# A change to a kernel

A Trainium2 kernel in raw Bass. Each change is traced through the code before it is run; then its result is given, and at the end why.

## The inputs

From the reference program:

~~~python
kernel_name = 'mk_vit_tower_cls_d2_tok_img1024_r4_108501'
~~~

The reference program's inputs, by name, type and shape:

~~~text
x: float32 [8, 1, 512, 256]
cls_tok: float32 [1, 1, 256]
L0_tok_w_qkv: float32 [768, 256]
L0_tok_b_qkv: float32 [768]
L0_tok_w_out: float32 [256, 256]
L0_tok_b_out: float32 [256]
L0_attn_W_alpha_w: float32 [256, 256]
L0_attn_W_alpha_b: float32 [256]
L0_attn_W_B_w: float32 [256, 256]
L0_attn_W_B_b: float32 [256]
L0_attn_W_C_w: float32 [256, 256]
L0_attn_W_C_b: float32 [256]
L0_attn_D_param: float32 [256]
L0_attn_ln_w: float32 [256]
L0_attn_ln_b: float32 [256]
L0_ffn_w1: float32 [1024, 256]
L0_ffn_conv_w: float32 [1024, 1, 3]
L0_ffn_conv_b: float32 [1024]
L0_ffn_w2: float32 [256, 1024]
L1_attn_W_in: float32 [1024, 256]
L1_attn_conv_w: float32 [512, 1, 4]
L1_attn_conv_b: float32 [512]
L1_attn_A_log: float32 [512, 16]
L1_attn_W_dt: float32 [512, 64]
L1_attn_b_dt: float32 [512]
L1_attn_W_B: float32 [16, 256]
L1_attn_W_C: float32 [16, 256]
L1_attn_W_out: float32 [256, 512]
L1_ffn_w_gate: float32 [1024, 256]
L1_ffn_w_up: float32 [1024, 256]
L1_ffn_w_down: float32 [256, 1024]
~~~

## The kernel

This version passes the check below. Parts that the changes do not touch are left out, as marked.

~~~python
# ... lines 1 to 3 stand in the diff
from concourse import mybir
F32 = mybir.dt.float32
BF16 = mybir.dt.bfloat16
ALU = mybir.AluOpType
ACT = mybir.ActivationFunctionType
AX_X = mybir.AxisListType.X
B, S, D = 8, 512, 256
T = S + 1
P = 128
KT = D // P
H, HD = 16, 16
HG = 4
NG = H // HG
QT = S // P
HID = 1024
HT = HID // P
DI, NS, DTR = 512, 16, 64
DT = DI // P
PAIR = 2
TURNS = B // PAIR
# ... lines 24 to 28 left out
BANK = 512
ROWS_MAX = 6 * HD
KROWS = ROWS_MAX + 2
Q_PARTS = (0, 0, 1, 0, 1, 2)
K_PARTS = (0, 1, 0, 2, 1, 0)
# ... lines 34 to 44 left out
DVE_TILES = 5
POOL_F = (1, 2, 4, 5, 7)
# ... lines 47 to 53 stand in the diff
    mine = [k for k in range(HT) if (k in shared) == (c in shared)]
    return p * len(mine) + mine.index(c) + 1
Q_STEPS = (3, 3, 4, 5)
QK_ORDER = ("q0", "k0", "q1", "k1")
QK_PLACE = (0, 2, 1, 3)
# ... lines 59 to 67 left out
def plan_fills():
    order = []
    def each(*names):
        for p in range(PAIR):
            order.extend((n, p) for n in names)
    def ln(q):
        each(f"mean{q}")
        each(f"var{q}")
    def quantiser(q):
        if q % 2:
            each(f"T{q}", f"I{q}", f"S{q}")
# ... lines 79 to 85 stand in the diff
        order.extend((None, None, ("v0", p), ("v1", p)))
    ln(0)
    each("a0", "a1", "u0", "u1")
    each("c0", "c1")
# ... lines 90 to 101 left out
    order.extend((f"d{c}", 1) for c in range(DT))
    order.extend((f"x{c}", 0) for c in range(DT))
    order.append(("first", 0))
    order.extend(IN_ORDER)
# ... lines 106 to 119 stand in the diff
LAG_ST, LAG_PV = 8, 10
M_TILE = 1
STEPS = HEADS + 5
O_STEP = LAG_PV + H + 3
# ... lines 124 to 147 left out
def plan_units():
    u = []
    for s in range(STEPS):
        for t in range(QT):
            if s < HEADS:
                u.append(("S", s, t))
            if t == M_TILE:
                u.extend(("M", m) for m, (h0, n) in enumerate(MAX_GROUPS) if s == h0 + n)
        if s in (O_STEP, O_STEP + 1):
            u.append(("O", 0, s - O_STEP))
# ... lines 158 to 163 stand in the diff
            return ctx.enter_context(nc.sbuf_tensor(name, shape, dt))
        signals = []
        def signal(name):
            signals.append(ctx.enter_context(nc.semaphore(name)))
            return signals[-1]
        wq = sb("wq", [P, KT, D]); wk = sb("wk", [P, KT, D]); wv = sb("wv", [P, KT, D])
# ... lines 170 to 172 left out
        w1 = sb("w1", [P, KT, HID], BF16); w2 = sb("w2", [P, HT, D], BF16)
# ... lines 174 to 196 left out
        onorm = sb("onorm", [P, NG, S])
        osb = sb("osb", [P, S]); lsum = sb("lsum", [P, S])
        negmax = sb("negmax", [P, 2, HG * QT])
        nm_rows = sb("nm_rows", [HG * QT, 2, P], BF16)
        bcp = sb("bcp", [96, PAIR, T + 1], BF16)
# ... lines 202 to 208 stand in the diff
            o = stacks[rows, h // HG, 0, h % HG:h % HG + n]
            return o if n > 1 else o[:, 0]
        def k_stack(rows, h, n=1):
            o = stacks[rows, h // HG, 1, h % HG:h % HG + n]
            return o if n > 1 else o[:, 0]
# ... lines 214 to 224 stand in the diff
                return big[:, o:o + HT * T].rearrange("p (c t) -> p c t", c=HT)
            return big[:, o:o + HT * (T + 1)].rearrange("p (c t) -> p c t", c=HT)[:, :, 1:T + 1]
        def padded(p, c):
            o = p * 2 * W8 + c * (T + 1)
# ... lines 229 to 278 left out
        def decay_pe(k):
            o = 6 * W4 + (1 + k % 2) * S
            return big[:, o:o + S]
        psum = ctx.enter_context(nc.psum_tensor("psum", [P, 8 * BANK], F32))
        def slot(name, p, rows=P):
# ... lines 284 to 289 stand in the diff
        def chunk(name, p, c):
            s, _ = FILLS[name, p]
            bank = psum[:, s * 2 * BANK:s * 2 * BANK + len(CHUNKS) * P].rearrange("p (c m) -> p c m", m=P)
# ... lines 293 to 313 left out
        turn_start = ctx.enter_context(nc.semaphore("turn_start"))
        pe_done, act_done, dve_done, pool_done = (
            ctx.enter_context(nc.semaphore(f"{n}_done")) for n in ("pe", "act", "dve", "pool"))
        weights_in = ctx.enter_context(nc.semaphore("weights_in"))
        raw_in = [ctx.enter_context(nc.semaphore(f"raw_in{n}")) for n in range(5)]
        qk_weights_in = ctx.enter_context(nc.semaphore("qk_weights_in"))
        wtot_full = ctx.enter_context(nc.semaphore("wtot_full"))
        setup_pool = ctx.enter_context(nc.semaphore("setup_pool"))
        setup_dve = ctx.enter_context(nc.semaphore("setup_dve"))
# ... lines 323 to 332 stand in the diff
        pads = signal("pads")
        parts_stored = signal("parts_stored")
        stacked0 = [signal(f"stacked0{j}") for j in range(NG)]
# ... lines 336 to 354 left out
        affine = signal("affine")
# ... lines 356 to 364 left out
        q_scaled = signal("q_scaled")
        pool_scaled = signal("pool_scaled")
        q_first = signal("q_first")
        q_lifted = signal("q_lifted")
        q_ready = signal("q_ready")
# ... lines 370 to 375 left out
        f_silu = signal("f_silu")
# ... lines 377 to 422 left out
        prod_max = signal("prod_max")
# ... lines 424 to 430 stand in the diff
        n_qk = len(qk_weights) + 1
# ... lines 432 to 438 stand in the diff
        def col(name, k=0):
            return vec[:, VEC[name] + k:VEC[name] + k + 1]
        def q_of(q, p):
            return q * PAIR + p + 1
# ... lines 443 to 448 left out
        def q_inverse(q, p):
# ... lines 450 to 457 stand in the diff
            for q in range(4):
                readers[f"T{q}", p] = (token_max, 2 * q_of(q, p))
                readers[f"I{q}", p] = (rows_copied, 2 * q_of(q, p) - 1)
# ... lines 461 to 469 left out
            for c in range(HT):
# ... lines 471 to 474 left out
                readers[f"U{c}", p] = (prod, HT * p + c + 1)
            for c in range(DT):
                readers[f"x{c}", p] = (m_tap, 3 * (DT * p + c) + 3)
# ... lines 478 to 488 stand in the diff
            def load_x(turn, p):
# ... lines 490 to 530 stand in the diff
                def stack_quarter(j, dst, slots, t0):
                    for n, part in enumerate(slots):
                        sp.dma_start(dst(slice(HD * n, HD * n + HD), HG * j, HG),
                                     heads_of(part, 2 * t0 + j)).then_inc(stacked1[j], 16)
                def stack_max(m):
                    h0, n = MAX_GROUPS[m]
                    sp.wait_ge(unit_free, UNITS["M", m] + 1)
# ... lines 538 to 549 stand in the diff
                            sp.wait_ge(parts_stored, 16)
                        sp.wait_ge(st_full, 2 * HG * m)
# ... lines 552 to 561 stand in the diff
                for done in (pe_done, act_done, dve_done, pool_done):
                    sp.wait_ge(done, i + 1)
                if not last:
                    sp.nop(nofuse=True)
                    sp.sem_clear(signal_range)
                    sp.nop().then_inc(turn_start, 1)
            with sp.Fori(0, TURNS - 1) as i:
                turn(i, False)
            turn(TURNS - 1, True)
            sp.wait_ge(stored, 16 * B)
        @block.tensor
# ... lines 573 to 585 stand in the diff
                    slot_free(name, p)
                    o = slot(name, p, rows)
                    for a, b in ((0, SPLIT), (SPLIT, T)):
                        for n, (lhs, rhs) in enumerate(products):
                            mm = nc.tensor.matmul(o[:, a:b], lhs, rhs[:, a:b], start=(n == 0),
                                                  stop=(n == len(products) - 1))
                    mm.then_inc(full[FILLS[name, p][0]], 1)
# ... lines 593 to 598 left out
                def convolve(p, c):
                    slot_free(f"v{c}c", p)
                    o, f = slot(f"v{c}c", p), padded(p, c)
                    for a, b in ((0, SPLIT), (SPLIT, T)):
                        for k in range(3):
                            mm = nc.tensor.matmul(o[:, a:b], tap(c, k), f[:, a + k:b + k], start=(k == 0), stop=(k == 2))
# ... lines 605 to 619 left out
                def token_maxima(q, pairs=range(PAIR)):
# ... lines 621 to 627 stand in the diff
                        else:
                            pe.wait_ge(absmax_part, q_of(q, p))
                        slot_free(f"T{q}", p)
                        for c, (t0, n) in enumerate(CHUNKS):
                            mm = nc.tensor.transpose(chunk(f"T{q}", p, c)[0:n, :], mid1(p, 6)[:, t0:t0 + n], ident[:, :])
                        mm.then_inc(full[FILLS[f"T{q}", p][0]], 1)
                def token_rows(q, pairs=range(PAIR)):
                    for p in pairs:
                        if f"I{q}_{p}" in WARM:
                            warm(f"I{q}", p, WARM[f"I{q}_{p}"])
                        for name, which, step in (("I", 2, q_inverse(q, p)), ("S", 3, q_step(q, p, Q_STEPS[q]))):
# ... lines 639 to 641 left out
                            for c, (t0, n) in enumerate(CHUNKS):
                                mm = nc.tensor.matmul(o[:, t0:t0 + n], tok[0:n, p, which, c:c + 1].broadcast_to([n, P]),
                                                      ident[0:n, 0:n], start=True, stop=True)
                            mm.then_inc(full[FILLS[f"{name}{q}", p][0]], 1)
                def down_project(f, name, wt):
                    for p in range(PAIR):
                        for c in range(KT):
                            slot_free(f"{name}{c}", p)
                        for tiles in (range(DVE_TILES), range(DVE_TILES, HT)):
# ... lines 651 to 654 left out
                            for c in range(KT):
                                o = slot(f"{name}{c}", p)
                                for a, b in ((0, SPLIT), (SPLIT, T)):
                                    for k in tiles:
                                        mm = nc.tensor.matmul(o[:, a:b], wt[:, k, c * P:(c + 1) * P],
# ... lines 660 to 663 left out
                def heads_product(name, p):
                    slot_free(name, p)
                    wt, c = (wq if name[0] == "q" else wk), int(name[1])
                    for k in range(KT):
                        mm = nc.tensor.matmul(flat_slot(name, p), wt[:, k, c * P:(c + 1) * P], xin[:, p, k],
                                              start=(k == 0), stop=(k == KT - 1))
                    mm.then_inc(full[FILLS[name, p][0]], 1)
                def v_product(p, c):
                    slot_free(f"v{c}", p)
                    o = flat_slot(f"v{c}", p).rearrange("p (t e) -> p t e", t=2)
                    for t in range(2):
                        q0 = (2 * c + t) * P
                        for k in range(KT):
# ... lines 677 to 688 stand in the diff
                                                  k_stack(slice(0, ROWS_MAX), h % H), start=True, stop=True).then_inc(
                                                      unit_full, 1)
                def shifted(h, t):
# ... lines 692 to 699 left out
                    mm = nc.tensor.matmul(st_unit(v)[:, t % 2], k_stack(slice(0, KROWS), h % H)[:, t * P:(t + 1) * P],
# ... lines 701 to 703 left out
                def values(g, t):
# ... lines 705 to 708 left out
                    for j in range(HG):
                        mm = nc.tensor.matmul(pv_bank[32 * j:32 * j + 32, :], vaug[:, g // NG, t, HG * (g % NG) + j],
# ... lines 711 to 713 left out
                def project_group(p, c, g):
                    mm = nc.tensor.matmul(unit(("O", p, c)), wo[:, g, c * P:(c + 1) * P], normed(NG * p + g),
# ... lines 716 to 869 left out
                def project(o, p, c):
                    for k in range(DT):
                        mm = nc.tensor.matmul(o, wout[:, k, c * P:(c + 1) * P], mid4(p, 0)[:, k, 1:T],
# ... lines 873 to 930 left out
                for p in range(PAIR):
                    for n, name in enumerate(GU_ORDER):
                        for part, b in BETWEEN.get(2 * HT * p + n, ()):
                            if part[0] == "T":
                                token_maxima(int(part[1]), (b,))
                            elif part[0] == "I":
                                token_rows(int(part[1]), (b,))
                        if n == 0:
# ... lines 939 to 945 stand in the diff
                keep_busy(flat_slot("y0", 0), WARM_END)
# ... lines 947 to 969 stand in the diff
                return nc.scalar.activation(o, a, func, **kw)
            def load_ln_exp():
                nc.scalar.preload_act_table_set("natural_log_exp_and_others")
# ... lines 973 to 989 stand in the diff
                            wait_full(act, f"{name}{q}", p)
                            run(mid1(p, 8 + n), slot(f"{name}{q}", p), ACT.Copy).then_inc(rows_copied, 1)
                def round_last(q, p):
                    o, y = mid_bf(p, 5, HT)[:, DVE_TILES:], big8(p, 0)[:, DVE_TILES:]
                    act.wait_ge(pool_scaled, PAIR * (q // 2) + p + 1)
                    run(y, y, ACT.Identity, bias=round_bias[:, 0:1]).then_inc(q_lifted, 1)
                    act.wait_ge(q_lifted, PAIR * (q // 2) + p + 1)
                    run(o, y, ACT.Identity, bias=round_bias[:, 1:2]).then_inc(q_ready, 1)
# ... lines 998 to 1008 left out
                def rstd(n, name, row, **kw):
                    for p in range(PAIR):
                        wait_full(act, name, p)
                        run(mid1(p, row), slot(name, p), ACT.Ln, **kw).then_inc(ln_rstd, 1)
# ... lines 1013 to 1026 stand in the diff
                        act.wait_ge(pv_done, h // HG - 1)
                    run(probs[:, h // HG % 2, h % HG, 2 * u:2 * u + 2], st_unit(v), ACT.Exp,
                        scale=HD ** -0.5).then_inc(probs_ready, 1)
                def copy_outputs(r):
# ... lines 1031 to 1033 left out
                    run(osb[:, :], pv_bank, ACT.Copy).then_inc(o_copied, 1)
# ... lines 1035 to 1214 left out
                for s in range(PAIR * HT + 5):
# ... lines 1216 to 1220 left out
                    if s < PAIR * HT and c in POOL_G:
                        wait_full(act, f"G{c}", p)
                        run(big8(p, 0)[:, c], slot(f"G{c}", p), ACT.Copy).then_inc(g_copied, 1)
# ... lines 1224 to 1228 left out
                    if 0 <= p < PAIR:
                        act.wait_ge(prod, HT * p + c + 1)
                        if c >= 3:
# ... lines 1232 to 1252 stand in the diff
            def affine2(o, a, s1, s2, op0, op1=ALU.bypass):
                return V.tensor_scalar(o, a, s1, s2, op0, op1)
# ... lines 1255 to 1268 left out
            for n, raw in enumerate(raws):
                dve.wait_ge(raw_in[n], 16)
                V.tensor_reduce(wsum[:, n:n + 1], raw, AX_X, ALU.add, apply_absolute_value=True).then_inc(setup_dve, 1)
                done += 1
            dve.wait_ge(wtot_full, 1)
            affine2(wscale[:, :], wtot, 1.0 / HID, 1e-5, ALU.mult, ALU.max).then_inc(setup_dve, 1)
            done += 1
            dve.wait_ge(setup_dve, done)
# ... lines 1277 to 1288 stand in the diff
            assert done + 1 == SETUP_DVE
            dve.wait_ge(qk_weights_in, 16 * n_qk)
# ... lines 1291 to 1297 stand in the diff
                    xc = [big_un(p) if q == 3 else mid2(p, 0) for p in range(PAIR)]
                    for p in range(PAIR):
                        wait_full(dve, f"mean{q}", p)
                        V.tensor_tensor(xc[p], stream(p), over_channels(slot(f"mean{q}", p)),
                                        ALU.subtract).then_inc(ln_centered, 1)
# ... lines 1303 to 1351 left out
                def quantise(q, p, a, y, o):
                    dve.wait_ge(rows_copied, 2 * q_of(q, p) - 1)
                    V.tensor_tensor(y, a, over_channels(mid1(p, 8), KT), ALU.mult).then_inc(q_scaled, 1)
                    dve.wait_ge(q_scaled, q_of(q, p))
                    affine2(o, y, ROUND, ROUND, ALU.add, ALU.subtract).then_inc(q_ready, 1)
                def scale_tiles(q, p):
                    n = DVE_TILES
                    dve.wait_ge(rows_copied, 2 * q_of(q, p) - 1)
                    V.tensor_tensor(big8(p, 0)[:, 0:n], big8(p, 1)[:, 0:n], over_channels(mid1(p, 8), n),
                                    ALU.mult).then_inc(q_scaled, 1)
                def round_tiles(q, p):
                    n = DVE_TILES
# ... lines 1364 to 1371 stand in the diff
                            V.tensor_tensor(mid2(p, 2)[:, c], slot(f"{name}{c}", p), mid1(p, 9), ALU.mult).then_inc(
                                res_scaled, 1)
                        for c in range(KT):
# ... lines 1375 to 1394 stand in the diff
                                    flat_slot(f"v{c}", p).rearrange("p (t h e) -> p t h e", t=2, h=H),
                                    bv[:, :].rearrange("p (h e) -> p h e", h=H).unsqueeze(1).broadcast_to(
                                        [P, 2, H, HD]), ALU.add).then_inc(v_ready, 1)
# ... lines 1398 to 1403 left out
                    V.tensor_reduce(negmax[:, m % 2, k:k + 1], unit(("S", h, t)), AX_X, ALU.max,
                                    negate=True).then_inc(unit_free, 1)
# ... lines 1406 to 1434 left out
                for s in range(STEPS):
                    for t in range(QT):
                        if s < HEADS:
                            take_max(s, t)
                        if t == M_TILE:
                            for m, (h0, n) in enumerate(MAX_GROUPS):
# ... lines 1441 to 1447 stand in the diff
                        add_v(1, 1)
                    for r in range(NGRP):
                        if s == V_LAST[r] and r < DVE_NORM:
                            dve.wait_ge(o_copied, r + 1)
                            V.stream_shuffle(lsum[:, :], osb[:, :], mask=SUMS).then_inc(l_shuffled, 1)
# ... lines 1453 to 1679 left out
                for s in range(PAIR * HT + 6):
# ... lines 1681 to 1687 left out
                    if s < PAIR * HT and c not in POOL_G:
                        dve.wait_ge(rows_copied, 2 * q_of(2, p))
                        wait_full(dve, f"G{c}", p)
                        V.tensor_tensor(big8(p, 0)[:, c], slot(f"G{c}", p), mid1(p, 9), ALU.mult).then_inc(g_dve, 1)
# ... lines 1692 to 1699 left out
                        running_max(p, c)
# ... lines 1701 to 1711 stand in the diff
            G.memset(ident[:, :], 0.0).then_inc(setup_pool, 1)
            G.memset(sel[:, :], 0.0).then_inc(setup_pool, 1)
# ... lines 1714 to 1716 left out
            for c in range(3):
                pool.wait_ge(setup_pool, 3 + c)
                G.affine_select(out=sel[:, :], in_=sel[:, :], compare_op=ALU.not_equal, fill=1.0, base=-32 * c,
                                pattern=[[-1, 32]], channel_multiplier=1).then_inc(setup_pool, 1)
            pool.wait_ge(setup_dve, SETUP_DVE)
# ... lines 1722 to 1734 stand in the diff
                    G.tensor_tensor(lsum[:, :], lsum[:, :], r, ALU.mult).then_inc(o_steps, 1)
                    pool.wait_ge(o_steps, 3 * g + 1)
                    G.tensor_scalar(lsum[:, :], lsum[:, :], -1.0, 2.0, ALU.mult, ALU.add).then_inc(o_steps, 1)
                    G.tensor_tensor(r, osb[:, :], r, ALU.mult).then_inc(o_steps, 1)
                    pool.wait_ge(o_steps, 3 * g + 3)
                    G.tensor_tensor(r, r, lsum[:, :], ALU.mult).then_inc(o_normed, 1)
# ... lines 1741 to 1863 left out
~~~

## The check

Each version is built for the chip and then run in the instruction-level simulator with its race detector on. The run must end, and the outputs must be finite and agree with the reference within bounds. A version can fail by a data race, a semaphore race, a deadlock, NaN or inf, wrong values, a read of memory that it has not written, or a refusal by the build. The simulator fills memory that was never written with NaN and refuses most reads of bytes that still belong to an earlier tile.

## Change 1, to the kernel above

~~~diff
--- before.py
+++ after.py
@@ -1,3 +1,4 @@
+from collections import namedtuple
 from contextlib import ExitStack
 import numpy as np
 import concourse.bass as bass
@@ -47,7 +48,7 @@
 POOL_G = (0, 2, 3, 5, 6)
 PE_CONV = (1, 2, 4, 7)
 CONV_LAG = 3
-WARM = {"affine": 20, "T0": 12, "I1_0": 10, "T1_1": 14, "I1_1": 6, "LN3": 8, "T2": 4, "T3_1": 14, "I3_1": 6}
+WARM = {"affine": 20, "T0": 12, "I1_0": 10, "T1_1": 14, "I1_1": 6, "LN3": 8, "T2": 4}
 WARM_O = 4
 WARM_END = 8
 def tile_count(shared, p, c):
@@ -79,7 +80,6 @@
         else:
             each(f"T{q}")
             each(f"I{q}", f"S{q}")
-    order.extend((n, 0) for n in QK_ORDER)
     for a, b in (QK_ORDER[:2], QK_ORDER[2:]):
         order.extend((None, None, (a, 1), (b, 1)))
     for p in range(PAIR):
@@ -106,14 +106,14 @@
     while len(order) % 4 != 2:
         order.append(None)
     order.extend(TAIL_FILLS)
-    quantiser_end = [("T3", 1), ("I3", 1), ("S3", 1)]
-    order.extend(quantiser_end)
-    each("y0", "y1")
+    order.extend([("n0", 0), ("T3", 1), ("n1", 0), ("I3", 1), None, ("S3", 1), None, ("y0", 0), None, ("y1", 0), None, None,
+                  ("y0", 1), None, ("y1", 1)])
     return order
 FILLS = {}
 for _i, _f in enumerate(plan_fills()):
     if _f:
         FILLS[_f] = (_i % 4, sum(1 for _s, _ in FILLS.values() if _s == _i % 4))
+NEXT = [FILLS[f"n{c}", 0][0] for c in range(2)]
 NFILL = [sum(1 for s, _ in FILLS.values() if s == k) for k in range(4)]
 NGRP = PAIR * NG
 HEADS = PAIR * H
@@ -158,6 +158,7 @@
     u += [("O", 1, 0), ("O", 1, 1)]
     return u
 UNITS = {k: i for i, k in enumerate(plan_units())}
+Ahead = namedtuple("Ahead", "full high rest mid low stacked")
 def build(nc, x, w, scratch, out):
     with ExitStack() as ctx:
         def sb(name, shape, dt=F32):
@@ -202,7 +203,9 @@
         big = sb("big", [P, 2 * (2 * HT * T + 16)])
         mid = sb("mid", [P, PAIR * 4 * DT * T])
         probs = big[:, 0:2 * HG * QT * S].rearrange("p (b j k q) -> p b j k q", b=2, j=HG, k=QT)
-        qkf = big[:, 0:PAIR * 4 * S].rearrange("p (b t q) -> p b t q", b=PAIR, t=4)
+        qkf = big[:, 4 * S:2 * 4 * S].rearrange("p (t q) -> p t q", t=4)
+        W8 = HT * T + 8
+        rest0 = [osb[:, :], lsum[:, :]] + [big[:, W8 + 1 + n * S:W8 + 1 + (n + 1) * S] for n in range(2)]
         mb = mid[:, 0:H * S].bitcast(BF16)
         stacks = mb[:, 0:2 * H * S].rearrange("p (j s h q) -> p j s h q", j=NG, s=2, h=HG)
         def q_stack(rows, h, n=1):
@@ -214,11 +217,9 @@
         vaug = mid[:, H * S:H * S + PAIR * QT * H * 32].rearrange("p (b k h e) -> p b k h e", b=PAIR, k=QT, h=H)
         spare_v = [mid[:, H * S + n * S:H * S + n * S + S] for n in range(4)]
         osb2, lsum2 = spare_v[:2]
-        o_ = H * S + PAIR * QT * H * 32
         parts = [t[:, o:o + 3 * 2 * S].bitcast(BF16).rearrange("p (c t q) -> p c t q", c=3, t=4)
-                 for t, o in ((mid, o_), (big, HG * QT * S))]
-        xin = big[:, 2 * HG * QT * S - PAIR * KT * S:2 * HG * QT * S].rearrange("p (b k q) -> p b k q", b=PAIR, k=KT)
-        W8 = HT * T + 8
+                 for t, o in ((big, W8 + 1 + 2 * S), (big, 2 * W8))]
+        xin = onorm[:, :, :].rearrange("p (b k) q -> p b k q", b=PAIR)
         def big8(p, n):
             o = p * 2 * W8 + n * (W8 + 1)
             if n:
@@ -284,6 +285,9 @@
             s, _ = FILLS[name, p]
             o = s * 2 * BANK + BANK - SPLIT
             return psum[0:rows, o:o + T]
+        def ahead_bank(k):
+            o = (2 * NEXT[k // 2] + k % 2) * BANK
+            return psum[:, o:o + BANK]
         def flat_slot(name, p):
             s, _ = FILLS[name, p]
             return psum[:, s * 2 * BANK:s * 2 * BANK + BANK]
@@ -323,10 +327,12 @@
         setup_act = ctx.enter_context(nc.semaphore("setup_act"))
         stored = ctx.enter_context(nc.semaphore("stored"))
         x_in = [ctx.enter_context(nc.semaphore(f"x_in{p}")) for p in range(PAIR)]
+        at_first = Ahead(*[ctx.enter_context(nc.semaphore(f"at_first_{n}")) for n in Ahead._fields])
         n_ln, n_q = 5 * PAIR, 4 * PAIR
         full = [signal(f"slot{k}_full") for k in range(4)]
         qk_high = signal("qk_high")
         qk_rest = signal("qk_rest")
+        ahead = Ahead(*[signal(f"ahead_{n}") for n in Ahead._fields])
         qk_mid = signal("qk_mid")
         qk_low = signal("qk_low")
         v_ready = signal("v_ready")
@@ -424,7 +430,7 @@
         half_max = signal("half_max")
         taps_ready = signal("taps_ready")
         raw_n = KT * HID
-        raws = [big[:, n * raw_n:(n + 1) * raw_n] for n in range(5)]
+        raws = [big[:, o:o + raw_n] for o in (0, raw_n, 2 * W8, 2 * W8 + raw_n, 2 * W8 + 2 * raw_n)]
         CLAMPED = [8 + 5 + 2 + n for n in (3, 5, 7, 9, 10)]
         raw_w = [(w1, "w1"), (w2, "w2"), (wg, "wg"), (wu, "wu"), (wd, "wd")]
         qk_weights = [(wq, "wq"), (wk, "wk")]
@@ -432,7 +438,7 @@
         plain = [(wv, "wv"), (wo, "wo"), (wa, "wa"), (wB, "wB"), (wC, "wC"), (wx, "wx"),
                  (wz, "wz"), (wbc, "wbc"), (wout, "wout")]
         n_plain = len(plain) + 2
-        wtot = psum[:, 7 * BANK:7 * BANK + 8]
+        wtot = psum[:, 2 * (1 - NEXT[0] % 2) * BANK:2 * (1 - NEXT[0] % 2) * BANK + 8]
         def heads_of(part, j):
             o = j % 2 * (P // 2)
             return scratch[part, j // 2, o:o + P // 2].rearrange("(d h) q -> d h q", d=HD)
@@ -450,8 +456,6 @@
             return q_step(q, p, 4 if q == 3 else 2)
         readers = {}
         for p in range(PAIR):
-            for k, name in enumerate(QK_ORDER):
-                readers[name, p] = (qk_rest, 12 + k + 1 if p else 3 * k + 1)
             for q in (0, 2, 3, 4):
                 readers[f"mean{q}", p] = (ln_centered, ln_of(q, p))
                 readers[f"var{q}", p] = (ln_rstd, 2 * PAIR * max(q, 1) + (2 * p if q == 4 else p) + 1)
@@ -478,11 +482,20 @@
                 readers[f"z{c}", p] = (z_silu, DT * p + c + 1)
                 readers[f"d{c}", p] = (sp_pre, DT * p + c + 1)
             readers["bc", p] = (bc_split, 6 * p + 2)
+        for k, name in enumerate(QK_ORDER):
+            readers[name, 1] = (qk_rest, k + 1)
+        for c in range(2):
+            readers[f"n{c}", 0] = (ahead.rest, 2 * c + 2)
         readers["first", 0] = (b_turned, 1)
         in_slot = {place: key for key, place in FILLS.items()}
         def wait_full(eng, name, p):
             s, n = FILLS[name, p]
             eng.wait_ge(full[s], n + 1)
+        def wait_ahead(eng, sems, k):
+            if sems is ahead and k % 2:
+                wait_full(eng, f"n{k // 2}", 0)
+            else:
+                eng.wait_ge(sems.full, k // 2 + 1 if sems is ahead else k + 1)
         block = ctx.enter_context(nc.Block())
         @block.sync
         def _(sp):
@@ -490,41 +503,34 @@
                 sp.dma_start(xin[:, p], x[turn * PAIR + p].rearrange("k p q -> p k q")).then_inc(x_in[p], 16)
             for n, (_, name) in enumerate(raw_w):
                 v = w[name].rearrange("(k p) c -> p k c", p=P)
-                sp.dma_start(big[:, n * raw_n:(n + 1) * raw_n].rearrange("p (k c) -> p k c", k=v.shape[1]),
-                             v).then_inc(raw_in[n], 16)
+                sp.dma_start(raws[n].rearrange("p (k c) -> p k c", k=v.shape[1]), v).then_inc(raw_in[n], 16)
             for t, name in qk_weights:
                 sp.dma_start(t[:, :, :], w[name].rearrange("(k p) c -> p k c", p=P)).then_inc(qk_weights_in, 16)
             sp.dma_start(vec[:, :], w["vec"]).then_inc(qk_weights_in, 16)
             load_x(0, 0)
-            sp.nop().then_inc(turn_start, 1)
             for t, name in plain:
                 sp.dma_start(t[:, :, :], w[name].rearrange("(k p) c -> p k c", p=P)).then_inc(weights_in, 16)
             sp.dma_start(wdt[:, :], w["wdt"]).then_inc(weights_in, 16)
             sp.dma_start(bv[:, :], w["bv"]).then_inc(weights_in, 16)
             load_x(0, 1)
+            def stack_part(j, part, stacked, of):
+                dst, slots = ((q_stack, Q_PARTS), (k_stack, K_PARTS))[of]
+                o = j % 2 * (P // 2)
+                for n, which in enumerate(slots):
+                    if which == part:
+                        sp.dma_start(dst(slice(HD * n, HD * n + HD), HG * j, HG),
+                                     parts[0][o:o + P // 2, part, QK_PLACE[2 * (j // 2) + of]]).then_inc(stacked, 16)
+            def stack_first(sems):
+                for part, made in enumerate((sems.high, sems.mid, sems.low)):
+                    for of in range(2):
+                        sp.wait_ge(made, of + 1)
+                        stack_part(0, part, sems.stacked, of)
+                sp.wait_ge(sems.stacked, 12 * 16)
+            stack_first(at_first)
+            sp.nop().then_inc(turn_start, 1)
             def turn(i, last):
-                def stack_heads(j):
-                    def rows(dst, slots, k, part):
-                        o = j % 2 * (P // 2)
-                        for n, which in enumerate(slots):
-                            if which == part:
-                                sp.dma_start(dst(slice(HD * n, HD * n + HD), HG * j, HG),
-                                             parts[0][o:o + P // 2, part, QK_PLACE[k]]).then_inc(stacked0[j], 16)
-                    q, k = 2 * (j // 2), 2 * (j // 2) + 1
-                    sp.wait_ge(qk_high, q + 1)
-                    rows(q_stack, Q_PARTS, q, 0)
-                    sp.wait_ge(qk_rest, 3 * q + 2)
-                    rows(q_stack, Q_PARTS, q, 1)
-                    sp.wait_ge(qk_high, k + 1)
-                    rows(k_stack, K_PARTS, k, 0)
-                    sp.wait_ge(qk_rest, 3 * q + 3)
-                    rows(q_stack, Q_PARTS, q, 2)
-                    sp.wait_ge(qk_rest, 3 * k + 2)
-                    rows(k_stack, K_PARTS, k, 1)
-                    sp.wait_ge(qk_rest, 3 * k + 3)
-                    rows(k_stack, K_PARTS, k, 2)
                 def store_parts():
-                    sp.wait_ge(qk_high, 8)
+                    sp.wait_ge(qk_high, 4)
                     sp.wait_ge(qk_mid, 4)
                     sp.wait_ge(qk_low, 4)
                     sp.dma_start(scratch.rearrange("c t p q -> p c t q"), parts[1]).then_inc(parts_stored, 16)
@@ -538,12 +544,19 @@
                     for c in range(2):
                         sp.dma_start(q_stack(slice(ROWS_MAX + c, ROWS_MAX + c + 1), h0 % H, n),
                                      nm_rows[0:QT * n, c, :]).then_inc(nm_stacked, 16)
-                for j in range(NG - 1):
-                    stack_heads(j)
+                def stack_rest(j):
+                    if j == NG // 2:
+                        sp.wait_ge(at_first.mid, 4)
+                        sp.wait_ge(at_first.low, 4)
+                    for part in range(3):
+                        for of in range(2):
+                            stack_part(j, part, stacked0[j], of)
+                for j in range(1, NG - 1):
+                    stack_rest(j)
                 for m in range(len(MAX_GROUPS)):
                     stack_max(m)
                     if m == 0:
-                        stack_heads(NG - 1)
+                        stack_rest(NG - 1)
                         store_parts()
                     if 1 <= m <= NG:
                         if m == 1:
@@ -552,10 +565,10 @@
                         stack_quarter(m - 1, q_stack, Q_PARTS, 0)
                         stack_quarter(m - 1, k_stack, K_PARTS, 2)
                 if not last:
-                    sp.wait_ge(q_ready, 4 * PAIR)
-                    sp.wait_ge(q_first, 2 * PAIR)
+                    sp.wait_ge(f_silu, HT * PAIR)
                     for p in range(PAIR):
                         load_x(i + 1, p)
+                    stack_first(ahead)
                 for p in range(PAIR):
                     sp.wait_ge(h_ready, 2 * PAIR + 2 * p + 2)
                     sp.dma_start(out[i * PAIR + p].rearrange("k p t -> p k t"), hres[:, p]).then_inc(stored, 16)
@@ -573,13 +586,25 @@
         def _(pe):
             pe.wait_ge(setup_pool, SETUP_POOL)
             pe.wait_ge(qk_weights_in, 16 * n_qk)
-            def turn_products(i):
+            def products_ahead(sems, k):
+                name = QK_ORDER[k]
+                wt, c = (wq if name[0] == "q" else wk), int(name[1])
+                for n in range(KT):
+                    mm = nc.tensor.matmul(ahead_bank(k), wt[:, n, c * P:(c + 1) * P], xin[:, 0, n], start=(n == 0),
+                                          stop=(n == KT - 1))
+                if sems is ahead and k % 2:
+                    mm.then_inc(full[FILLS[f"n{k // 2}", 0][0]], 1)
+                else:
+                    mm.then_inc(sems.full, 1)
+            def turn_products(i, last):
+                pe.wait_ge(turn_start, i + 1)
+                pe.nop(nofuse=True)
                 pe.wait_ge(setup_dve, SETUP_DVE)
                 pe.wait_ge(setup_act, SETUP_ACT)
                 pe.wait_ge(weights_in, 16 * n_plain)
                 def slot_free(name, p):
                     s, n = FILLS[name, p]
-                    if n:
+                    if n and not (last and in_slot[s, n - 1][0] in ("n0", "n1")):
                         sig, k = readers[in_slot[s, n - 1]]
                         pe.wait_ge(sig, k)
                 def fill(name, p, products, rows=P):
@@ -621,7 +646,7 @@
                     for p in pairs:
                         if q % 2 == 0 and p == 0:
                             warm(f"T{q}", p, WARM[f"T{q}"])
-                        elif q % 2 and p == 1:
+                        elif q == 1 and p == 1:
                             warm(f"T{q}", p, WARM[f"T{q}_1"])
                         if q == 3:
                             pe.wait_ge(prod_max, (HT - 1) * (p + 1))
@@ -677,12 +702,11 @@
                             mm = nc.tensor.matmul(o[:, t], xin[:, p, k, q0:q0 + P], wv[:, k],
                                                   start=(k == 0), stop=(k == KT - 1))
                     mm.then_inc(full[FILLS[f"v{c}", p][0]], 1)
-                pe.wait_ge(qk_rest, 4)
                 def unit_ready(key):
                     if UNITS[key] >= 3:
                         pe.wait_ge(unit_free, UNITS[key] - 2)
                 def scores(h, t):
-                    if t == 0 and h % HG == 0:
+                    if t == 0 and h % HG == 0 and h:
                         pe.wait_ge((stacked0 if h < H else stacked1)[h % H // HG], 12 * 16)
                     unit_ready(("S", h, t))
                     nc.tensor.matmul(unit(("S", h, t)), q_stack(slice(0, ROWS_MAX), h % H)[:, t * P:(t + 1) * P],
@@ -939,7 +963,19 @@
                             pe.wait_ge(q_ready, q_of(2, p))
                         wt, c = (wg if name[0] == "G" else wu), int(name[1])
                         fill(name, p, [(wt[:, k, c * P:(c + 1) * P], mid_bf(p, 1, 2)[:, k]) for k in range(KT)])
+                def next_heads(c):
+                    slot_free(f"n{c}", 0)
+                    if last:
+                        nc.tensor.matmul(flat_slot(f"n{c}", 0), w1[:, 0, 0:P], w1[:, 0, 0:BANK], start=True,
+                                         stop=True).then_inc(full[NEXT[c]], 1)
+                        return
+                    if c == 0:
+                        pe.wait_ge(x_in[0], i * 16 + 32)
+                    for k in (2 * c, 2 * c + 1):
+                        products_ahead(ahead, k)
+                next_heads(0)
                 token_maxima(3, (1,))
+                next_heads(1)
                 token_rows(3, (1,))
                 down_project(1, "y", wd)
                 pe.wait_ge(res_scaled, 2 * PAIR + 1)
@@ -947,23 +983,14 @@
                 for s in range(4):
                     pe.wait_ge(full[s], NFILL[s])
                 pe.drain().then_inc(pe_done, 1)
-            def first_products(turn):
-                pe.wait_ge(turn_start, turn + 1)
-                pe.nop(nofuse=True)
-                pe.wait_ge(x_in[0], turn * 16 + 16)
-                for name in QK_ORDER:
-                    wt, c = (wq if name[0] == "q" else wk), int(name[1])
-                    for k in range(KT):
-                        mm = nc.tensor.matmul(flat_slot(name, 0), wt[:, k, c * P:(c + 1) * P], xin[:, 0, k],
-                                              start=(k == 0), stop=(k == KT - 1))
-                    mm.then_inc(full[FILLS[name, 0][0]], 1)
             pe.wait_ge(setup_dve, 8 + len(raw_w))
             nc.tensor.matmul(wtot, mean_w[:, :], wsum[:, :], start=True, stop=True).then_inc(wtot_full, 1)
-            first_products(0)
+            pe.wait_ge(x_in[0], 16)
+            for k in range(4):
+                products_ahead(at_first, k)
             with pe.Fori(0, TURNS - 1) as i:
-                turn_products(i)
-                first_products(i + 1)
-            turn_products(TURNS - 1)
+                turn_products(i, False)
+            turn_products(TURNS - 1, True)
         @block.scalar
         def _(act):
             def run(o, a, func, **kw):
@@ -973,17 +1000,17 @@
             act.wait_ge(qk_weights_in, 16 * n_qk)
             act.wait_ge(setup_dve, 8)
             run(aneg[:, :], vec[:, VEC["alog"]:VEC["alog"] + DT * NS], ACT.Exp).then_inc(setup_act, 1)
-            def copy_high(p):
-                for name, c in zip(QK_ORDER, QK_PLACE):
-                    wait_full(act, name, p)
-                    run(parts[p][:, 0, c], flat_slot(name, p), ACT.Identity,
-                        bias=col("b" + name[0], int(name[1]))).then_inc(qk_high, 1)
-            def first_copies(turn):
-                act.wait_ge(turn_start, turn + 1)
+            def high_ahead(sems, k):
+                name = QK_ORDER[k]
+                wait_ahead(act, sems, k)
+                run(parts[0][:, 0, QK_PLACE[k]], ahead_bank(k), ACT.Identity,
+                    bias=col("b" + name[0], int(name[1]))).then_inc(sems.high, 1)
+            def mid_ahead(sems, k):
+                act.wait_ge(sems.rest, k + 1)
+                run(parts[0][:, 1, QK_PLACE[k]], rest0[k], ACT.Copy).then_inc(sems.mid, 1)
+            def turn_functions(i, last):
+                act.wait_ge(turn_start, i + 1)
                 act.nop(nofuse=True)
-                load_ln_exp()
-                copy_high(0)
-            def turn_functions():
                 def copy_rows(q, pairs=range(PAIR)):
                     for p in pairs:
                         for n, name in enumerate(("I", "S")):
@@ -1013,14 +1040,20 @@
                     for p in range(PAIR):
                         act.wait_ge(ln_rstd, 2 * PAIR * n + p + 1)
                         run(mid1(p, row), mid1(p, row), ACT.Exp, scale=-0.5).then_inc(ln_rstd, 1)
-                copy_high(1)
+                for name, c in zip(QK_ORDER, QK_PLACE):
+                    wait_full(act, name, 1)
+                    run(parts[1][:, 0, c], flat_slot(name, 1), ACT.Identity,
+                        bias=col("b" + name[0], int(name[1]))).then_inc(qk_high, 1)
                 for k, c in enumerate(QK_PLACE):
-                    act.wait_ge(qk_rest, 12 + k + 1)
-                    run(parts[1][:, 1, c], qkf[:, 1, c], ACT.Copy).then_inc(qk_mid, 1)
+                    act.wait_ge(qk_rest, k + 1)
+                    run(parts[1][:, 1, c], qkf[:, c], ACT.Copy).then_inc(qk_mid, 1)
                 act.wait_ge(qk_low, 4)
                 def exponentials(h, u):
                     v = 2 * h + u
                     act.wait_ge(st_full, v + 1)
+                    if v == 4:
+                        for j in range(1, NG):
+                            act.wait_ge(stacked0[j], 12 * 16)
                     if v == 2 * HG:
                         act.wait_ge(parts_stored, 16)
                     if h >= 2 * HG and h % HG == 0 and u == 0:
@@ -1232,21 +1265,38 @@
                             act.wait_ge(prod_max, (HT - 1) * p + c - 2)
                         run(mid1(p, 4 + c % 2) if c else mid1(p, 6), big8(p, 1)[:, c], ACT.Abs).then_inc(prod_abs, 1)
                 round_last(3, 0)
+                if not last:
+                    load_ln_exp()
+                    act.wait_ge(q_scaled, q_of(3, 0))
+                    act.wait_ge(pool_scaled, PAIR + 1)
+                    for k in range(4):
+                        high_ahead(ahead, k)
                 copy_rows(3, (1,))
+                if not last:
+                    for k in range(2):
+                        mid_ahead(ahead, k)
                 round_last(3, 1)
+                if not last:
+                    for k in range(2, 4):
+                        mid_ahead(ahead, k)
                 act.wait_ge(g_silu, HT * PAIR)
                 act.wait_ge(rows_copied, 2 * n_q)
                 act.drain().then_inc(act_done, 1)
-            first_copies(0)
+            load_ln_exp()
             for n, ((t, _), raw) in enumerate(zip(raw_w, raws)):
                 act.wait_ge(setup_dve, CLAMPED[n])
                 run(t[:, :, :].rearrange("p k c -> p (k c)"), raw, ACT.Identity, bias=round_bias[:, 1:2]).then_inc(
                     setup_act, 1)
+                if n in (1, 2):
+                    for k in (2 * n - 2, 2 * n - 1):
+                        high_ahead(at_first, k)
+                if n in (2, 4):
+                    for k in (n - 2, n - 1):
+                        mid_ahead(at_first, k)
             act.wait_ge(setup_act, SETUP_ACT)
             with act.Fori(0, TURNS - 1) as i:
-                turn_functions()
-                first_copies(i + 1)
-            turn_functions()
+                turn_functions(i, False)
+            turn_functions(TURNS - 1, True)
         @block.vector
         def _(dve):
             V = nc.vector
@@ -1277,12 +1327,28 @@
             V.reciprocal(winv[:, :], wscale[:, :]).then_inc(setup_dve, 1)
             done += 1
             dve.wait_ge(setup_dve, done)
+            def rest_ahead(sems, k):
+                name = QK_ORDER[k]
+                dve.wait_ge(sems.high, k + 1)
+                V.scalar_tensor_tensor(out=rest0[k], in0=ahead_bank(k), scalar=col("b" + name[0], int(name[1])),
+                                       in1=parts[0][:, 0, QK_PLACE[k]], op0=ALU.add, op1=ALU.subtract).then_inc(
+                                           sems.rest, 1)
+            def low_ahead(sems, k):
+                dve.wait_ge(sems.mid, k + 1)
+                V.tensor_tensor(parts[0][:, 2, QK_PLACE[k]], rest0[k], parts[0][:, 1, QK_PLACE[k]],
+                                ALU.subtract).then_inc(sems.low, 1)
             for n in range(len(raws) + 1):
                 if n < len(raws):
                     affine2(raws[n], raws[n], winv[:, n:n + 1], 1.0, ALU.mult, ALU.min).then_inc(setup_dve, 1)
                 if n:
                     dve.wait_ge(setup_dve, done + max(2 * n - 2, 1))
                     affine2(raws[n - 1], raws[n - 1], -1.0, ROUND, ALU.max, ALU.add).then_inc(setup_dve, 1)
+                if n in (3, 4):
+                    for k in (2 * n - 6, 2 * n - 5):
+                        rest_ahead(at_first, k)
+                if n == 4:
+                    for k in range(2):
+                        low_ahead(at_first, k)
             done += 2 * len(raws)
             dve.wait_ge(setup_act, 1)
             affine2(aneg[:, :], aneg[:, :], -1.0, None, ALU.mult).then_inc(setup_dve, 1)
@@ -1291,7 +1357,9 @@
             dve.wait_ge(weights_in, 16 * n_plain)
             dve.wait_ge(setup_dve, SETUP_DVE)
             dve.wait_ge(setup_act, SETUP_ACT)
-            with dve.Fori(0, TURNS) as i:
+            for k in range(2, 4):
+                low_ahead(at_first, k)
+            def turn_vectors(i, last):
                 dve.wait_ge(turn_start, i + 1)
                 dve.nop(nofuse=True)
                 def layer_norm(q, stream):
@@ -1364,8 +1432,8 @@
                     y, o = big8(p, 0), mid_bf(p, 5, HT)
                     dve.wait_ge(q_scaled, q_of(q, p))
                     affine2(o[:, 0:n], y[:, 0:n], ROUND, ROUND, ALU.add, ALU.subtract).then_inc(q_first, 1)
-                def add_ffn(f, name):
-                    for p in range(PAIR):
+                def add_ffn(f, name, pairs=range(PAIR)):
+                    for p in pairs:
                         dve.wait_ge(rows_copied, 2 * q_of(2 * f + 1, p))
                         for c in range(KT):
                             wait_full(dve, f"{name}{c}", p)
@@ -1375,20 +1443,12 @@
                             dve.wait_ge(res_scaled, 2 * PAIR * f + 2 * p + c + 1)
                             V.tensor_tensor(hres[:, p, c], hres[:, p, c], mid2(p, 2)[:, c], ALU.add).then_inc(
                                 h_ready, 1)
-                def split_qk(p, k):
+                def split_qk(k):
                     name, c = QK_ORDER[k], QK_PLACE[k]
-                    hi, mi, lo = (parts[p][:, n, c] for n in range(3))
-                    dve.wait_ge(qk_high, 4 * p + k + 1)
-                    V.scalar_tensor_tensor(out=qkf[:, p, c], in0=flat_slot(name, p),
-                                           scalar=col("b" + name[0], int(name[1])), in1=hi, op0=ALU.add,
+                    dve.wait_ge(qk_high, k + 1)
+                    V.scalar_tensor_tensor(out=qkf[:, c], in0=flat_slot(name, 1),
+                                           scalar=col("b" + name[0], int(name[1])), in1=parts[1][:, 0, c], op0=ALU.add,
                                            op1=ALU.subtract).then_inc(qk_rest, 1)
-                    if p == 0:
-                        dve.wait_ge(qk_rest, 3 * k + 1)
-                        V.tensor_copy(mi, qkf[:, p, c]).then_inc(qk_rest, 1)
-                        dve.wait_ge(qk_rest, 3 * k + 2)
-                        V.tensor_tensor(lo, qkf[:, p, c], mi, ALU.subtract).then_inc(qk_rest, 1)
-                for k in range(4):
-                    split_qk(0, k)
                 def add_v(p, c):
                     wait_full(dve, f"v{c}", p)
                     V.tensor_tensor(vaug[:, p, 2 * c:2 * c + 2, :, 0:HD],
@@ -1441,7 +1501,7 @@
                                 if s == h0 + n:
                                     split_max(m)
                     if 1 <= s < 5:
-                        split_qk(1, s - 1)
+                        split_qk(s - 1)
                     if 5 <= s < 8:
                         add_v((s - 5) // 2, (s - 5) % 2)
                     if s == 7:
@@ -1701,11 +1761,24 @@
                 scale_tiles(3, 0)
                 scales(3, 1)
                 round_tiles(3, 0)
+                if not last:
+                    for k in range(4):
+                        rest_ahead(ahead, k)
                 scale_tiles(3, 1)
+                if not last:
+                    for k in range(2):
+                        low_ahead(ahead, k)
                 round_tiles(3, 1)
-                add_ffn(1, "y")
+                add_ffn(1, "y", (0,))
+                if not last:
+                    for k in range(2, 4):
+                        low_ahead(ahead, k)
+                add_ffn(1, "y", (1,))
                 dve.wait_ge(h_ready, 4 * PAIR)
                 dve.drain().then_inc(dve_done, 1)
+            with dve.Fori(0, TURNS - 1) as i:
+                turn_vectors(i, False)
+            turn_vectors(TURNS - 1, True)
         @block.gpsimd
         def _(pool):
             G = nc.gpsimd
@@ -1722,13 +1795,12 @@
             with pool.Fori(0, TURNS) as i:
                 pool.wait_ge(turn_start, i + 1)
                 pool.nop(nofuse=True)
-                pool.wait_ge(qk_rest, 12)
                 G.memset(stacks[ROWS_MAX:KROWS, :, 1].rearrange("p j h q -> p j (h q)"), 1.0).then_inc(pads, 1)
                 pool.wait_ge(pads, 1)
                 G.memset(vaug[:, :, :, :, HD:32].rearrange("p b k h e -> p (b k h) e"), 1.0).then_inc(pads, 1)
                 for k, c in enumerate(QK_PLACE):
                     pool.wait_ge(qk_mid, k + 1)
-                    G.tensor_tensor(parts[1][:, 2, c], qkf[:, 1, c], parts[1][:, 1, c], ALU.subtract).then_inc(qk_low, 1)
+                    G.tensor_tensor(parts[1][:, 2, c], qkf[:, c], parts[1][:, 1, c], ALU.subtract).then_inc(qk_low, 1)
                 for g in range(DVE_NORM):
                     pool.wait_ge(l_inverse, 2 * g + 2)
                     r = normed(g)
~~~

### Trace

1. Hunks in order.
   - The import adds `namedtuple`, and `WARM` loses T3_1 and I3_1.
   - `plan_fills` drops the four p=0 QK fills, and its tail becomes n0, T3, n1, I3, -, S3, -, y0, -, y1, -, -, y0(1), -, y1(1). `NEXT` holds the slots of n0 and n1.
   - `Ahead` is a record of six semaphores.
   - `qkf`, `parts` and `xin` move and `rest0` is added: `xin` is now `onorm`, and both `parts` lie in `big`.
   - `ahead_bank` is added; `at_first` (outside `signal()`) and `ahead` (inside) are added. `raws`, `wtot` and the readers change.
   - SP gets `stack_first` and `stack_rest`, an earlier `load_x`, and a later first `turn_start`.
   - PE gets `products_ahead` and `next_heads`; the `qk_rest` wait and the head 0 wait go.
   - ACT gets `high_ahead`, `mid_ahead`, and waits on `stacked0` at v == 4.
   - DVE gets `rest_ahead`, `low_ahead`, and a peeled last turn. Pool loses its `qk_rest` wait.

2. Addresses in `big`, in fp32 words. W8 = 8*513+8 = 4112. `rest0[2..3]` is 4113..5137, `parts[0]` is 5137..8209, `parts[1]` is 8224..11296, and `qkf` is 2048..4096. The raws are 0..4096 and 8224..14368. The size is 16448, so all fit. During setup, `parts[0]` and `rest0[2..3]` lie in the gap between the raws.

3. Does `probs` overwrite live data? Head 1 (v=2,3) covers `qkf`. `act.wait_ge(qk_low, 4)` precedes all exponentials, and Pool's low part is the last reader. v=4 covers 4096..5120, which is `rest0[2..3]`; v=5 enters `parts[0]`. The v == 4 wait on stacked0[1..3] covers both, because `stack_rest(2)` first waits for `at_first.low` 4. v=8 begins at 8192 and waits for `parts_stored`. Each overlap is guarded.

4. Can that v == 4 wait hang? `stacked0[3]` is issued after `stack_max(0)`, which needs unit M0 and `st_full` ≥ 0. M0 needs the score maxima of the first group. `HG * QT` rows allow at most 4 heads, so M0 falls at step 4 or earlier. The DVE waits met there include `unit_full`, from PE's scores, whose `stacked0[1]` is issued before `stack_max(0)`, and `qk_high`, which ACT raises before any exponential. No cycle appears.

5. Setup counts. `CLAMPED` is 18, 20, 22, 24, 25. DVE reaches 22 at n=3 and then waits for high 1, 2. ACT issues those after its n=1 cast, which needs 20. At n=4 DVE has reached 24 and wants high 3, 4, which ACT gives after n=2 (22). Low 0, 1 wants mid 1, 2; ACT gives them at n=2 from rest 1, 2 of DVE's n=3. ACT's n=4 needs 25, which DVE gives at n=5; mid 2, 3 then uses rest 3, 4. PE needs `setup_dve` 13 and `x_in` 16, both independent. DVE reads `col(...)` before its own `qk_weights_in` wait, but only after `sems.high`, which ACT raised after waiting for those weights. No cycle, and the read is ordered.

6. First start of a turn. `stack_first(at_first)` waits only for k=0, 1, then 12*16; Q_PARTS and K_PARTS give 6+6 DMAs. Can PE overwrite banks of k=2, 3 too early? `turn_products` waits for SETUP_DVE, whose last increments follow `rest_ahead(3)` on DVE's strict FIFO, and rest waited for high. `stack_rest(2)` waits for mid 4 and low 4. Closed.

7. `wtot` against the first products. n0 and n1 are two places apart, so their slots have one parity. `2 * (1 - NEXT[0] % 2) * BANK` is a slot of the other parity. Its DVE read is ordered before turn 0 by SETUP_DVE.

8. Tail slots, relative: n0 in 0, T3, S3 and y1(0) in 1, n1 in 2, I3 and y0(0) in 3, y0(1) in 0, y1(1) in 2. PE's program order agrees with the order in each slot. The readers of n0 and n1 are rest 2 and 4. In the last turn the dummy matmul increments the same `full`, and `slot_free` skips only its missing reader. `NFILL` stays right. The dummy has N=512, one bank, in bf16.

9. `wait_ahead` for `ahead`: k=0 and 2 wait for full 1 and 2; k=1 and 3 wait for the slot count. The increments match. ACT reading one bank while DVE reads another raises no bank collision.

10. Is data still live under `parts[0]` at the tail? big8(0,1) is 4113..8217. ACT waits for `q_scaled` 7 and `pool_scaled` 3, the two last scalers of (3,0), before writing. DVE writes rest0[2..3] after high. big8(0,0) ends by 4112, and p=1 starts at 8224. Clean.

11. Tail cycle check. DVE's rest waits for ACT high. ACT high waits for PE's n0 and n1 and for DVE's scale (3,0), which is issued earlier. DVE's `scales(3, 1)` waits for T3(1) behind n0. n0 takes the position T3(1) had, so its predecessor is unchanged. The contents of TAIL_FILLS are left out. I3 and S3 follow, then ACT `copy_rows`, mid 0, 1, DVE scale (3,1), low 0, 1. y0(1) waits for rest 2, already issued. No cycle in printed lines.

12. `xin` in `onorm`. v products and p=1 products read it before PV of group 0, and `normed` is written only after `o_copied`. The next `load_x` waits for `f_silu` 16, behind the projections. PE waits `i * 16 + 32`: 32 at i=0, 64 at i=2. These count correctly.

13. `stack_first(ahead)` writes `stacks` j=0, words 0..2048 of `mid`, slots 0..3 of p=0. PE's reads of `mid_bf(0, 1, 2)` precede n0 on PE. Does `mid2(0, 2)` in `add_ffn` collide? Its definition is left out. A unit of one row would put `mid_bf(p, 5, HT)` over `mid1(p, 6)` and `mid1(p, 8)`; with a unit of two rows it sits at slots 10..13 and `mid2(0, 2)` at 4..5, clear of the stacks. The latter fits the printed uses, but it is not shown.

14. Clearing. `ahead` is cleared at turn end after all four done signals, and SP itself waited for all stacked DMAs. `at_first` is made outside `signal()`, so it keeps its value and later `stack_rest` waits pass; those turns are ordered by `dve_done` and `act_done`. `qk_rest` and `qk_high` now count only p=1, and the printed waits use 1..4. `stacked0[0]` has no printed waiter left.

15. Tables. `load_ln_exp()` runs once in setup and in each tail that has a successor; the Copy and Identity after it are in every set, as the Trainium skill's ScalarE page states for cheap functions.

16. Weighing. No printed line gives a certain fault. The riskiest new access is the early stack write into `mid` beside `add_ffn`, open only through a left-out definition. Next is `parts[0]` over big8(0,1), closed by `act.wait_ge(q_scaled, q_of(3, 0))` together with `act.wait_ge(pool_scaled, PAIR + 1)`. A pass is the forecast; a data race is the runner-up.

Verdict before the run: it passes the check (chance of passing: 77 in 100).

### Result

The version passed the check. It also gave the right result on a Trainium2 chip.

## Why change 1 passed

A near version failed with a data race:

~~~text
RaceCondition: Single-core race (core 0)
READ(big) without proper synchronization with prior op WRITE(big) which is Activation instruction #13, but this READ is only synchronized with Activation instructions through #10. The current op is SDMA packets on HWDGE queue of SP (qSPDynamicHW) engines 0,1,2,3,4,5,6,7,8,9,10,11,12,13,14,15 (#51 on engine 0).
Prior Instruction I-4972 : ACT Activation wait:S[at_first_rest]>=3 out=[dt.bfloat16@big_set+12834:[[32896, 128], [1, 512]]] in=[dt.float32@big_set+4113:[[16448, 128], [1, 512]], 0, 1, 0] func=ActivationFunctionType.Copy  update:S[at_first_mid]++1
[cut]
~~~

From that version to this one:

~~~diff
--- before.py
+++ after.py
@@ -328,4 +328,5 @@
         stored = ctx.enter_context(nc.semaphore("stored"))
         x_in = [ctx.enter_context(nc.semaphore(f"x_in{p}")) for p in range(PAIR)]
+        at_first = Ahead(*[ctx.enter_context(nc.semaphore(f"at_first_{n}")) for n in Ahead._fields])
         n_ln, n_q = 5 * PAIR, 4 * PAIR
         full = [signal(f"slot{k}_full") for k in range(4)]
@@ -333,5 +334,4 @@
         qk_rest = signal("qk_rest")
         ahead = Ahead(*[signal(f"ahead_{n}") for n in Ahead._fields])
-        at_first = Ahead(*[ctx.enter_context(nc.semaphore(f"at_first_{n}")) for n in Ahead._fields])
         qk_mid = signal("qk_mid")
         qk_low = signal("qk_low")
@@ -546,4 +546,7 @@
                                      nm_rows[0:QT * n, c, :]).then_inc(nm_stacked, 16)
                 def stack_rest(j):
+                    if j == NG // 2:
+                        sp.wait_ge(at_first.mid, 4)
+                        sp.wait_ge(at_first.low, 4)
                     for part in range(3):
                         for of in range(2):
~~~

The easiest place to break is the read of `parts[0]` by SP's stack DMAs in the first turn. `stack_first(at_first)` waits only for `made, of + 1`, so SP knows mid 2 and low 2 at most. The DMAs of `stack_rest(2)` and `stack_rest(3)` read the places of k=2 and 3. In this version `sp.wait_ge(at_first.mid, 4)` and `sp.wait_ge(at_first.low, 4)` stand before them; the near version lacks both.

The message fits exactly. Counted from the `aneg` Exp, ACT's eighth to tenth instructions are high 3, mid 0 and mid 1, and the thirteenth is mid 2. The output at bf16 12834 is 2*5137 + 2048 + 512: part 1, place `QK_PLACE[2]`. Its input at 4113 is `rest0[2]`. The reader is likely the part 1 copy of j=2; the message does not name its operands.

The rule comes from the message and the code: a DMA's read needs its issuer to have waited for the writer's completion. `at_first` also moved out from among the `signal()` semaphores. Had it been cleared with them, the new waits would likely block in the second turn (not run; `signal_range` is left out). `turn_start` cannot replace the waits: SP raises it itself.

The trace in hindsight. The forecast was right. Step 6 decided it with "`stack_rest(2)` waits for mid 4 and low 4", and step 14 explained why those waits still pass after a clear. Steps 2 and 5 supplied the addresses and the order of the setup parts. Step 14's reason is incomplete: the near version also makes `at_first` with `nc.semaphore` and not `signal()`, only between `signal()` calls, so its place relative to `signal_range` matters too. Step 13 rested on a left-out definition of `mid2` and `mid_bf`; the pass and the chip run show no fault there. Step 11 left TAIL_FILLS open and found no cycle in printed lines; the run ended, so none arose. Step 12's order of `onorm` reads and step 14's clear also lean partly on left-out lines. Step 16 ranked the stack write beside `add_ffn` as riskiest, while the near version failed at the setup parts that step 6 had closed.

To carry over. When a DMA issuer takes over data made in stages during setup, check that it waits for the last stage of every place it reads, not just the first places. When such a one-time semaphore is waited on in a loop, check that it is outside the range that the loop clears.
